# A change to a kernel

A Trainium2 kernel in Tile for eight cores. Each change is traced through the code before it is run; then its result is given, and at the end why.

## The inputs

From the reference program:

~~~python
kernel_name = 'mk_seq_postln_d1_jaxref_r8_26aad3'
_drawn_inputs = setup_float32
def setup_float32(seed: int=0):
    np.random.seed(seed)
    _w = jnp.asarray
    def _L0_attn_setup():
        import jax, jax.numpy as jnp
        import numpy as np
        import math
        NUM_HEADS = 8
        D_HEAD = 128
        DEPTH = 1
        LAMBDA_INIT = 0.8 - 0.6 * math.exp(-0.3 * DEPTH)
        EPS = 1e-05
        key = jax.random.key(0)
        ks = jax.random.split(key, 10)
        B, N, D = (2, 256, 128)
        s = 0.02
        return {'X': jax.random.normal(ks[0], (B, N, D), jnp.float32), 'Wq': jax.random.normal(ks[1], (2 * D_HEAD * NUM_HEADS, D), jnp.float32) * s, 'Wk': jax.random.normal(ks[2], (2 * D_HEAD * NUM_HEADS, D), jnp.float32) * s, 'Wv': jax.random.normal(ks[3], (2 * D_HEAD * NUM_HEADS, D), jnp.float32) * s, 'Wo': jax.random.normal(ks[4], (D, 2 * D_HEAD * NUM_HEADS), jnp.float32) * s, 'lambda_q1': jax.random.normal(ks[5], (NUM_HEADS, D_HEAD), jnp.float32) * 0.1, 'lambda_k1': jax.random.normal(ks[6], (NUM_HEADS, D_HEAD), jnp.float32) * 0.1, 'lambda_q2': jax.random.normal(ks[7], (NUM_HEADS, D_HEAD), jnp.float32) * 0.1, 'lambda_k2': jax.random.normal(ks[8], (NUM_HEADS, D_HEAD), jnp.float32) * 0.1, 'rms_scale': jnp.ones((2 * D_HEAD,), jnp.float32)}
    _L0_attn_in = _L0_attn_setup()
    def _L0_ffn_setup():
        import jax, jax.numpy as jnp
        import numpy as np
        NUM_EXPERTS = 8
        EXPERT_CAPACITY = 2.0
        key = jax.random.key(0)
        k1, k2, k3, k4 = jax.random.split(key, 4)
        B, T, C, H, E = (4, 512, 128, 512, NUM_EXPERTS)
        x = jax.random.normal(k1, (B, T, C), jnp.float32)
        gate_w = jax.random.normal(k2, (C, E), jnp.float32) * 0.02
        w1 = jax.random.normal(k3, (E, C, H), jnp.float32) * 0.02
        w2 = jax.random.normal(k4, (E, H, C), jnp.float32) * 0.02
        return {'x': x, 'gate_w': gate_w, 'w1': w1, 'w2': w2}
    _L0_ffn_in = _L0_ffn_setup()
    _d = {'L0_attn_X': _L0_attn_in['X'], 'L0_attn_Wq': _L0_attn_in['Wq'], 'L0_attn_Wk': _L0_attn_in['Wk'], 'L0_attn_Wv': _L0_attn_in['Wv'], 'L0_attn_Wo': _L0_attn_in['Wo'], 'L0_attn_lambda_q1': _L0_attn_in['lambda_q1'], 'L0_attn_lambda_k1': _L0_attn_in['lambda_k1'], 'L0_attn_lambda_q2': _L0_attn_in['lambda_q2'], 'L0_attn_lambda_k2': _L0_attn_in['lambda_k2'], 'L0_attn_rms_scale': _L0_attn_in['rms_scale'], 'L0_ffn_gate_w': _L0_ffn_in['gate_w'], 'L0_ffn_w1': _L0_ffn_in['w1'], 'L0_ffn_w2': _L0_ffn_in['w2']}
    _x0 = _d['L0_attn_X']
    _d['L0_attn_X'] = jax.random.normal(jax.random.fold_in(jax.random.key(0), 1), (2, 1024, 128), dtype=_x0.dtype)
    del _x0
    return _d
def setup_float32(seed=0):
    import zlib
    import numpy as np
    out = dict(_drawn_inputs(seed))
    spreads = {'L0_attn_rms_scale': (1.0, 0.2)}
    factors = {'L0_attn_lambda_k2': 3.025, 'L0_ffn_gate_w': 5.373, 'L0_ffn_w1': 4.805, 'L0_ffn_w2': 4.739}
    for name, (base, spread) in spreads.items():
        noise = np.random.default_rng([zlib.crc32(name.encode()), seed]).standard_normal(out[name].shape)
        drawn = base * np.exp(spread * noise) if base else spread * noise
        out[name] = jnp.asarray(drawn.astype(out[name].dtype))
    for name, factor in factors.items():
        out[name] = (out[name] * factor).astype(out[name].dtype)
    return out
def setup_inputs():
    return {k: jnp.asarray(v).astype(jnp.bfloat16) for k, v in setup_float32(0).items()}
~~~

## The kernel

This version passes the check below.

~~~python
import math
import concourse.bass as bass
from concourse import mybir
from concourse.libnrt import PhysicalAddress, get_dma_mask_from_physical, logical_to_physical_core_id
from concourse.masks import make_identity
F32 = mybir.dt.float32
F16 = mybir.dt.float16
BF = mybir.dt.bfloat16
ALU = mybir.AluOpType
ACTF = mybir.ActivationFunctionType
ENG = mybir.EngineType
LAMBDA_INIT = 0.8 - 0.6 * math.exp(-0.3)
SCALE = 1.0 / math.sqrt(128.0)
EPS = 1e-5
GROUP = [list(range(8))]
ROUNDS = 4
CAND = 32
S_MIN = 1.0
S_MAX = 32768.0
def input_shard_spec():
    return {"L0_attn_X": ("core_a", None, None)}
def kernel(tc, ins, outs):
    nc = tc.nc
    with tc.manual_schedule(engines={ENG.PE, ENG.Activation, ENG.DVE, ENG.Pool, ENG.SP}):
        kernel_body(tc, nc, ins, outs)
def kernel_body(tc, nc, ins, outs):
    X = ins["L0_attn_X"]
    out = outs[0]
    with tc.sbuf_pool(name="cst", bufs=1) as cst, tc.sbuf_pool(
        name="work", bufs=3
    ) as work, tc.psum_pool(name="pM", bufs=1) as pM:
        wqo = cst.tile([128, 2, 128], BF, name="wqo")
        wko = cst.tile([128, 2, 128], BF, name="wko")
        wvo = cst.tile([128, 2, 128], BF, name="wvo")
        woo = cst.tile([128, 128, 2], BF, name="woo")
        wq0 = cst.tile([128, 2, 128], BF, name="wq0")
        wk0 = cst.tile([128, 2, 128], BF, name="wk0")
        xk = cst.tile([128, 8, 128], BF, name="xk")
        w1 = cst.tile([128, 8, 512], BF, name="w1")
        w2 = cst.tile([128, 8, 4, 128], BF, name="w2")
        gw = cst.tile([128, 8], BF, name="gw")
        gs = cst.tile([128, 2], BF, name="gs")
        lam4 = cst.tile([8, 4, 128], BF, name="lam4")
        Wq, Wk, Wv, Wo = (ins["L0_attn_W" + c] for c in "qkvo")
        pairs = "(p j) d -> p j d"
        z = cst.tile([128, 2, 128], F32, name="z")
        warm = cst.tile([128, 512], BF, name="warm")
        idb = cst.tile([128, 128], BF, name="idb")
        nc.scalar.dma_start(out=xk[:], in_=X[0].rearrange("(p t) d -> p t d", t=8))
        pid_sp = nc.sync.partition_id()
        hrow = bass.ds(pid_sp * 256, 256)
        nc.scalar.dma_start(out=wq0[:], in_=Wq[0:256, :].rearrange(pairs, j=2))
        nc.scalar.dma_start(out=wk0[:], in_=Wk[0:256, :].rearrange(pairs, j=2))
        nc.vector.memset(warm[:], 0.0)
        make_identity(nc, idb[:])
        nc.scalar.preload_act_table_set("natural_log_exp_and_others")
        nc.sync.dma_start(out=wqo[:], in_=Wq[hrow, :].rearrange(pairs, j=2))
        nc.sync.dma_start(out=wko[:], in_=Wk[hrow, :].rearrange(pairs, j=2))
        nc.sync.dma_start(out=gw[:], in_=ins["L0_ffn_gate_w"][:, :])
        nc.sync.dma_start(out=gs[:], in_=ins["L0_attn_rms_scale"].rearrange("(p j) -> p j", j=2))
        nc.sync.dma_start(out=woo[:], in_=Wo[:, hrow].rearrange("d (p j) -> d p j", j=2))
        nc.sync.dma_start(out=wvo[:], in_=Wv[hrow, :].rearrange(pairs, j=2))
        for i, n in enumerate(("lambda_q1", "lambda_k1", "lambda_q2", "lambda_k2")):
            nc.sync.dma_start(out=lam4[:, i], in_=ins["L0_attn_" + n][:, :])
        idf = cst.tile([128, 128], F32, name="idf")
        idh = cst.tile([128, 136], F16, name="idh")
        onesf = cst.tile([128, 128], F32, name="onesf")
        onesb = cst.tile([128, 128], BF, name="onesb")
        onesh = cst.tile([128, 128], F16, name="onesh")
        mhalf = cst.tile([128, 2], F32, name="mhalf")
        epst = cst.tile([128, 1], F32, name="epst")
        xk1 = cst.tile([128, 8, 130], BF, name="xk1")
        nc.vector.memset(onesb[:], 1.0)
        nc.vector.memset(onesf[:], 1.0)
        nc.vector.memset(onesh[:], 1.0)
        nc.vector.memset(mhalf[:], -0.5)
        nc.vector.memset(epst[:], EPS)
        nc.vector.memset(xk1[:, :, 128:130], 1.0)
        ci = cst.tile([128, CAND], mybir.dt.int32, name="ci")
        cand = cst.tile([128, ROUNDS, CAND], F32, name="cand")
        step = cst.tile([128, ROUNDS, CAND], F32, name="step")
        nc.vector.tensor_copy(idf[:], idb[:])
        nc.vector.tensor_copy(idh[:, 0:128], idb[:])
        nc.gpsimd.tensor_copy(xk1[:, 0:4, 0:128], xk[:, 0:4])
        nc.gpsimd.tensor_copy(xk1[:, 4:8, 0:128], xk[:, 4:8])
        allo = cst.tile([128, 2, 2, 4, 128], BF, name="allo")
        xoT = cst.tile([128, 256], BF, name="xoT")
        xT = cst.tile([128, 8, 128], BF, name="xT")
        M0 = cst.tile([128, 256], F16, name="M0")
        ownM = cst.tile([128, 256], F16, name="ownM")
        ownG = cst.tile([128, 264], F16, name="ownG")
        allM = cst.tile([128, 8, 256], F16, name="allM")
        allG = cst.tile([128, 8, 264], F16, name="allG")
        QT = cst.tile([128, 8, 512], F16, name="QT")
        nlam = cst.tile([128, 8], F32, name="nlam")
        acc = cst.tile([128, 2, 136], F32, name="acc")
        gsf = cst.tile([128, 2], F32, name="gsf")
        gwc = cst.tile([128, 8], F32, name="gwc")
        gwl = cst.tile([128, 8], F16, name="gwl")
        woT = cst.tile([128, 2, 136], F16, name="woT")
        rall = cst.tile([128, 8, 2, 2], F32, name="rall")
        okc = cst.tile([128, 1], F32, name="okc")
        flag = cst.tile([1, 1], mybir.dt.int32, name="flag")
        pid = nc.vector.partition_id()
        pid_pool = nc.gpsimd.partition_id()
        own_x = xk[:].rearrange("p (j c) d -> p j c d", j=2)[:, :, bass.ds(pid % 4, 1)].rearrange("p j o d -> p j (o d)")
        x1 = cst.tile([128, 2, 128], F32, name="x1")
        x1b = cst.tile([128, 2, 128], BF, name="x1b")
        x1lo = cst.tile([128, 2, 128], BF, name="x1lo")
        x1T = cst.tile([128, 256], BF, name="x1T")
        p = cst.tile([128, 2, 8], F32, name="p")
        pall = cst.tile([128, 8, 16], F32, name="pall")
        tall = cst.tile([128, 8, 2], F32, name="tall")
        wm = cst.tile([128, 2, 8], F32, name="wm")
        st = cst.tile([128, 2, 6], F32, name="st")
        mv = cst.tile([128, 2, 2], F32, name="mv")
        rstd = cst.tile([128, 2], F32, name="rstd")
        fin = cst.tile([128, 2, 128], BF, name="fin")
        def rstd_of(j):
            nc.scalar.activation(rstd[:, j : j + 1], mv[:, j, 1:2], ACTF.Ln, bias=epst[:])
            nc.scalar.activation(rstd[:, j : j + 1], rstd[:, j : j + 1], ACTF.Exp, scale=-0.5)
        mxn = cst.tile([128, 2], F32, name="mxn")
        gd = cst.tile([128, 2, 8], F32, name="gd")
        se = cst.tile([128, 2], F32, name="se")
        pe = cst.tile([128, 2, 8], F32, name="pe")
        def gate_max(j):
            nc.vector.tensor_reduce(mxn[:, j : j + 1], acc[:, j, 128:136], axis=mybir.AxisListType.X, op=ALU.max)
        def gate_sub(j):
            nc.vector.tensor_scalar(gd[:, j], acc[:, j, 128:136], mxn[:, j : j + 1], None, op0=ALU.subtract)
        def gate_exp(j):
            nc.scalar.activation(
                pe[:, j], gd[:, j], ACTF.Exp, scale=rstd[:, j : j + 1], accum_out=se[:, j : j + 1]
            )
        def x1b_of(j):
            nc.vector.tensor_scalar(
                x1b[:, j], acc[:, j, 0:128], mv[:, j, 0:1], rstd[:, j : j + 1], op0=ALU.subtract, op1=ALU.mult
            )
        def x1T_of(j, t):
            nc.tensor.transpose(t[:], x1b[:, j], idb[:])
            nc.vector.tensor_copy(x1T[:, j * 128 : j * 128 + 128], t[:])
        def gate_p(j):
            nc.vector.reciprocal(se[:, j : j + 1], se[:, j : j + 1])
            nc.vector.tensor_scalar(p[:, j], pe[:, j], se[:, j : j + 1], None, op0=ALU.mult)
        ve = cst.tile([128, 1], F32, name="ve")
        gt = cst.tile([128, 8], F32, name="gt")
        gq = cst.tile([128, 8], F32, name="gq")
        def gate_half(j):
            nc.vector.tensor_scalar(
                gd[:, j], acc[:, j, 128:136], mxn[:, j : j + 1], 0.5, op0=ALU.subtract, op1=ALU.mult
            )
        def rstd_pool(j):
            nc.vector.tensor_scalar(ve[:], mv[:, j, 1:2], EPS, None, op0=ALU.add)
            nc.gpsimd.tensor_tensor(rstd[:, j : j + 1], ve[:], mhalf[:, 0:1], op=ALU.pow)
        def gate_tanh(j):
            nc.scalar.activation(gt[:], gd[:, j], ACTF.Tanh, scale=rstd[:, j : j + 1])
            nc.vector.tensor_scalar(gq[:], gt[:], -1.0, 1.0, op0=ALU.mult, op1=ALU.add)
            nc.vector.reciprocal(gq[:], gq[:])
            nc.vector.scalar_tensor_tensor(
                out=pe[:, j], in0=gt[:], scalar=1.0, in1=gq[:], op0=ALU.add, op1=ALU.mult, accum_out=se[:, j : j + 1]
            )
        EARLY = 8
        SOON = (1, 2, 3, 4, 0, 5)
        hps = {}
        hts = {}
        def f1_mm(e, j, half=None):
            if (e, j) not in hps:
                pool, tag = (pM, "mB") if (e, j) == (0, 0) else (py, "Y") if j == 0 and 4 <= e < 7 else (ph, "h")
                hps[e, j] = pool.tile([128, 4, 128], F32, tag=tag, name="h")
            for k in range(4) if half is None else (2 * half, 2 * half + 1):
                nc.tensor.matmul(
                    hps[e, j][:, k], lhsT=w1[:, e, bass.ds(k, 128, 4)], rhs=x1T[:, j * 128 : j * 128 + 128],
                    start=True, stop=True,
                )
        def f1_gelu(e, j):
            hts[e, j] = work.tile([128, 4, 128], BF, tag="hT", bufs=16, name="hT")
            nc.scalar.activation(hts[e, j][:], hps[e, j][:], ACTF.Gelu)
        def norm(rs, lam, us, js, P):
            t1 = {}
            for j in js:
                nc.vector.reciprocal(rs[:, j], us[j][:, :, 128])
            for j in js:
                t1[j] = work.tile([128, 128], F32, tag="t1%d" % j, name="t1")
                nc.vector.tensor_scalar(
                    t1[j][:], us[j][:, 1, 0:128], rs[:, j, 1:2], lam, op0=ALU.mult, op1=ALU.mult
                )
            for j in js:
                nc.vector.scalar_tensor_tensor(
                    out=P[:, j], in0=us[j][:, 0, 0:128], scalar=rs[:, j, 0:1], in1=t1[j][:],
                    op0=ALU.mult, op1=ALU.add,
                )
        def fmisc(shape, dt):
            v = hps[2, 0][:].rearrange("p k n -> p (k n)").bitcast(dt)
            if len(shape) == 2:
                return v[:, 0 : shape[1]]
            return v[:, 0 : shape[1] * shape[2]].rearrange("p (a b) -> p a b", a=shape[1])
        def safe_attention(x1p):
            with tc.sbuf_pool(name="fb", bufs=1) as fb:
                nc.scalar.preload_act_table_set("natural_log_exp_and_others")
                xTf = fb.tile([128, 8, 128], F32, name="xTf")
                xoTf = fb.tile([128, 256], F32, name="xoTf")
                nc.vector.tensor_copy(xTf[:], xT[:])
                nc.vector.tensor_copy(xoTf[:], xoT[:])
                nc.vector.tensor_copy(acc[:, :, 0:128], own_x)
                t = fmisc([128, 2, 8], F32)
                for j in range(2):
                    nc.tensor.matmul(
                        t[:, j], lhsT=xoTf[:, j * 128 : j * 128 + 128], rhs=gwc[:], start=True, stop=True
                    )
                nc.vector.tensor_copy(acc[:, :, 128:136], t[:])
                with tc.For_i(0, 8, 1) as h:
                    rows = bass.ds(h * 256, 256)
                    wq = fb.tile([128, 2, 128], BF, tag="wq", name="wq")
                    wk = fb.tile([128, 2, 128], BF, tag="wk", name="wk")
                    nc.sync.dma_start(out=wq[:], in_=Wq[rows, :].rearrange("(m p) d -> p m d", m=2))
                    nc.sync.dma_start(out=wk[:], in_=Wk[rows, :].rearrange("(m p) d -> p m d", m=2))
                    us = fb.tile([128, 2, 2, 129], F32, tag="us", name="us")
                    with tc.For_i(0, 2, 1) as m:
                        wqm = fb.tile([128, 128], BF, tag="wqm", name="wqm")
                        wkm = fb.tile([128, 128], BF, tag="wkm", name="wkm")
                        nc.vector.tensor_copy(wqm[:], wq[:, bass.ds(m, 1)].rearrange("p o d -> p (o d)"))
                        nc.vector.tensor_copy(wkm[:], wk[:, bass.ds(m, 1)].rearrange("p o d -> p (o d)"))
                        Mf = fb.tile([128, 128], F32, tag="Mf", name="Mf")
                        Qf = fb.tile([128, 128], F32, tag="Qf", name="Qf")
                        t = fmisc([128, 128], F32)
                        nc.tensor.matmul(t[:], lhsT=wqm[:], rhs=wkm[:], start=True, stop=True)
                        nc.vector.tensor_copy(Mf[:], t[:])
                        with tc.For_i(0, 2, 1) as j:
                            xj = fb.tile([128, 128], F32, tag="xj", name="xj")
                            nc.vector.tensor_copy(xj[:], xoTf[:, bass.ds(j * 128, 128)])
                            t = fmisc([128, 128], F32)
                            nc.tensor.matmul(t[:], lhsT=Mf[:], rhs=xj[:], start=True, stop=True)
                            nc.vector.tensor_copy(Qf[:], t[:])
                            s = [hps[k, 0][:].rearrange("p k n -> p (k n)") for k in (0, 3)]
                            for k in range(2):
                                nc.tensor.matmul(
                                    s[k], lhsT=Qf[:],
                                    rhs=xTf[:, 4 * k : 4 * k + 4].rearrange("p t q -> p (t q)"), start=True, stop=True,
                                )
                            mx2 = fb.tile([128, 2], F32, tag="mx2", name="mx2")
                            mx = fb.tile([128, 1], F32, tag="mx", name="mx")
                            e = fb.tile([128, 8, 128], F16, tag="e", name="fe")
                            eT = fb.tile([128, 8, 128], F16, tag="eT", name="feT")
                            for k in range(2):
                                nc.vector.tensor_reduce(mx2[:, k : k + 1], s[k], axis=mybir.AxisListType.X, op=ALU.max)
                            nc.vector.tensor_reduce(mx[:], mx2[:], axis=mybir.AxisListType.X, op=ALU.max)
                            nc.vector.tensor_scalar(mx[:], mx[:], -SCALE, None, op0=ALU.mult)
                            for k in range(2):
                                nc.scalar.activation(
                                    e[:, 4 * k : 4 * k + 4].rearrange("p t q -> p (t q)"), s[k], ACTF.Exp, scale=SCALE,
                                    bias=mx[:],
                                )
                            t = fmisc([128, 8, 128], F16)
                            for k in range(8):
                                nc.tensor.transpose(t[:, k], e[:, k], idh[:, 0:128])
                            nc.vector.tensor_copy(eT[:], t[:])
                            u = fmisc([128, 129], F32)
                            for k in range(8):
                                nc.tensor.matmul(
                                    u[:], lhsT=eT[:, k], rhs=xk1[:, k, 0:129], start=(k == 0), stop=(k == 7)
                                )
                            nc.vector.tensor_copy(us[:, bass.ds(j, 1), bass.ds(m, 1)].rearrange("p o m f -> p (o m f)"), u[:])
                    P = fb.tile([128, 2, 128], F16, tag="P", name="fP")
                    PT = fb.tile([128, 2, 128], F16, tag="PT", name="fPT")
                    ss = fb.tile([128, 2], F32, tag="ss", name="fss")
                    junk = fb.tile([128, 128], F32, tag="junk", name="fjunk")
                    rs = fb.tile([128, 2, 2], F32, tag="rs", name="frs")
                    lam = fb.tile([128, 1], F32, tag="lam", name="flam")
                    nc.vector.tensor_copy(lam[:], nlam[:, bass.ds(h, 1)])
                    norm(rs, lam[:], [us[:, j] for j in range(2)], (0, 1), P)
                    t = fmisc([128, 2, 128], F16)
                    for j in range(2):
                        nc.tensor.transpose(t[:, j], P[:, j], idh[:, 0:128])
                    nc.vector.tensor_copy(PT[:], t[:])
                    for j in range(2):
                        gn = fmisc([128, 264], F32)
                        nc.tensor.matmul(
                            gn[:], lhsT=PT[:, j], rhs=allG[:, bass.ds(h, 1)].rearrange("p o f -> p (o f)"),
                            start=True, stop=True,
                        )
                        nc.vector.tensor_tensor_reduce(
                            out=junk[:], in0=gn[:, 0:128], in1=P[:, j], scale=1.0 / 256, scalar=EPS,
                            op0=ALU.mult, op1=ALU.add, accum_out=ss[:, j : j + 1],
                        )
                        nc.scalar.activation(ss[:, j : j + 1], ss[:, j : j + 1], ACTF.Ln)
                        nc.scalar.activation(ss[:, j : j + 1], ss[:, j : j + 1], ACTF.Exp, scale=-0.5)
                        nc.vector.scalar_tensor_tensor(
                            out=acc[:, j], in0=gn[:, 128:264], scalar=ss[:, j : j + 1], in1=acc[:, j],
                            op0=ALU.mult, op1=ALU.add,
                        )
                for j in range(2):
                    nc.vector.bn_stats(st[:, j], acc[:, j, 0:128])
                    nc.vector.bn_aggr(mv[:, j], st[:, j])
                for j in range(2):
                    gate_max(j)
                    gate_sub(j)
                    rstd_of(j)
                    x1b_of(j)
                    gate_exp(j)
                    gate_p(j)
                    if j:
                        nc.tensor.transpose(x1p[:], x1b[:, j], idb[:])
                    else:
                        x1T_of(j, fmisc([128, 128], BF))
                nc.scalar.preload_act_table_set("gelu_and_others")
                for e in SOON:
                    for k in range(4):
                        nc.tensor.matmul(
                            hps[2, 0][:, k], lhsT=w1[:, e, bass.ds(k, 128, 4)], rhs=x1T[:, 0:128], start=True, stop=True
                        )
                    nc.scalar.activation(hts[e, 0][:], hps[2, 0][:], ACTF.Gelu)
                for e in range(EARLY):
                    if e not in SOON:
                        f1_mm(e, 0)
        def misc(shape, dt, tag="mA", name="misc"):
            return pM.tile(shape, dt, tag=tag, name=name)
        with tc.psum_pool(name="pS", bufs=3) as pS, tc.psum_pool(name="pU", bufs=3) as pU:
            def heat(n, cols=512):
                t = pU.tile([128, 512], F32, tag="U", name="heat") if cols == 256 else misc([128, 512], F32, "mA")
                for _ in range(n):
                    nc.tensor.matmul(t[:, 0:cols], lhsT=warm[:, 0:128], rhs=warm[:, 0:cols], start=True, stop=True)
            def maps(dst, wq, wk, ts):
                for j in range(2):
                    for m in range(2):
                        nc.tensor.matmul(
                            ts[m][:], lhsT=wq[m * 64 : m * 64 + 64, j], rhs=wk[m * 64 : m * 64 + 64, j],
                            start=(j == 0), stop=(j == 1),
                        )
                nc.scalar.copy(dst[:, 0:128], ts[0][:])
                nc.vector.tensor_copy(dst[:, 128:256], ts[1][:])
            def own_maps():
                maps(ownM, wqo, wko, [pU.tile([128, 128], F32, tag="U", name="pmap") for _ in range(2)])
            def own_gate():
                nc.vector.tensor_copy(gsf[:], gs[:])
                t = misc([128, 8], F32, tag="mB", name="pgm")
                nc.tensor.matmul(t[:], lhsT=onesb[:], rhs=gw[:], start=True, stop=True)
                nc.vector.scalar_tensor_tensor(
                    out=gwc[:], in0=t[:], scalar=-1.0 / 128, in1=gw[:], op0=ALU.mult, op1=ALU.add
                )
                nc.vector.tensor_copy(idh[:, 128:136], gwc[:])
            def own_wo():
                t = misc([128, 2, 136], F32, tag="mA", name="pwo")
                for j in range(2):
                    nc.tensor.matmul(t[:, j], lhsT=woo[:, :, j], rhs=idh[:], start=True, stop=True)
                for j in range(2):
                    nc.vector.tensor_scalar(
                        woT[:, j], t[:, j], gsf[:, j : j + 1], 1.0 - LAMBDA_INIT, op0=ALU.mult, op1=ALU.mult
                    )
            def own_gn():
                t = misc([128, 264], F32, tag="mB", name="pgn")
                for j in range(2):
                    nc.tensor.matmul(t[:, 0:128], lhsT=wvo[:, j], rhs=wvo[:, j], start=(j == 0), stop=(j == 1))
                for j in range(2):
                    nc.tensor.matmul(t[:, 128:264], lhsT=wvo[:, j], rhs=woT[:, j], start=(j == 0), stop=(j == 1))
                nc.vector.tensor_copy(ownG[:], t[:])
            pid_pe = nc.tensor.partition_id()
            heat(7, 256)
            tq = pS.tile([128, 2, 128], BF, tag="S", name="pxo")
            for j in range(2):
                nc.tensor.transpose(
                    tq[:, j], xk[:, bass.ds(pid_pe % 4 + 4 * j, 1), :].rearrange("p o d -> p (o d)"), idb[:]
                )
            nc.vector.tensor_copy(xoT[:], tq[:].rearrange("p j q -> p (j q)"))
            tk = [pS.tile([128, 4, 128], BF, tag="S", name="pxk") for _ in range(2)]
            def keys(k0):
                for k in (k0, k0 + 1):
                    nc.tensor.transpose(tk[k0 // 4][:, k % 4], xk[:, k], idb[:])
            keys(0)
            nc.scalar.copy(xT[:, 0:2], tk[0][:, 0:2])
            maps(M0, wq0, wk0, [misc([128, 128], F32, tag=tag, name="pmap") for tag in ("mA", "mB")])
            own_maps()
            def emit_q(h, src):
                if h == 0:
                    for m, eng in ((0, nc.vector.tensor_copy), (1, nc.scalar.copy)):
                        t = misc([128, 256], F32, tag="mA" if m == 0 else "mB", name="pq0")
                        nc.tensor.matmul(
                            t[:], lhsT=src[:, m * 128 : m * 128 + 128], rhs=xoT[:], start=True, stop=True
                        )
                        eng(QT[:, h, m * 256 : m * 256 + 256], t[:])
                    return
                t = pS.tile([128, 512], F32, tag="S", name="pq")
                for m in range(2):
                    nc.tensor.matmul(
                        t[:, m * 256 : m * 256 + 256], lhsT=src[:, m * 128 : m * 128 + 128], rhs=xoT[:],
                        start=True, stop=True,
                    )
                nc.vector.tensor_copy(QT[:, h], t[:])
            emit_q(0, M0)
            keys(2)
            nc.scalar.copy(xT[:, 2:4], tk[0][:, 2:4])
            keys(4)
            keys(6)
            nc.vector.tensor_copy(xT[:, 4:8], tk[1][:])
            ls = cst.tile([8, 2], F32, name="ls")
            le = cst.tile([8, 2], F32, name="le")
            def lam_a():
                pr = work.tile([8, 128], F32, name="pr")
                for i in range(2):
                    nc.vector.tensor_tensor_reduce(
                        out=pr[:], in0=lam4[:, 2 * i], in1=lam4[:, 2 * i + 1], scale=1.0, scalar=0.0,
                        op0=ALU.mult, op1=ALU.add, accum_out=ls[:, i : i + 1],
                    )
                nc.scalar.activation(le[:], ls[:], ACTF.Exp)
                nc.vector.tensor_tensor(gwl[:], gwc[:], idh[:, 128:136], op=ALU.subtract)
            def lam_b():
                nl8 = cst.tile([8, 1], F32, name="nl8")
                nc.vector.scalar_tensor_tensor(
                    out=nl8[:], in0=le[:, 1:2], scalar=-LAMBDA_INIT, in1=le[:, 0:1], op0=ALU.add, op1=ALU.subtract
                )
                dl = cst.tile([8, 8], F32, name="dl")
                nc.vector.tensor_scalar(dl[:], idf[0:8, 0:8], nl8[:], None, op0=ALU.mult)
                return dl
            def lam_c(dl):
                t = misc([128, 3, 8], F32, name="plam")
                nc.tensor.matmul(t[:, 0], lhsT=onesf[0:8, :], rhs=dl[:], start=True, stop=True)
                for j in range(2):
                    for k, g in enumerate((idh[:, 128:136], gwl[:])):
                        nc.tensor.matmul(
                            t[:, 1 + j], lhsT=xoT[:, j * 128 : j * 128 + 128], rhs=g, start=(k == 0), stop=(k == 1),
                        )
                nc.vector.tensor_copy(nlam[:], t[:, 0])
                nc.vector.tensor_copy(acc[:, :, 128:136], t[:, 1:3])
                nc.vector.tensor_copy(acc[:, :, 0:128], own_x)
            U = {}
            E = {}
            PP = {}
            def unit_of(i):
                j, r = divmod(i - 8, 28)
                return 1 + r // 4, j, r % 4
            def qk(i):
                s = pS.tile([128, 512], F32, tag="S", name="S")
                if i < 8:
                    nc.tensor.matmul(s[:], lhsT=xT[:, i], rhs=QT[:, 0], start=True, stop=True)
                else:
                    h, j, u = unit_of(i)
                    qv = QT[:, h].rearrange("p (m j q) -> p m j q", m=2, j=2)[:, :, j]
                    for k in range(2):
                        nc.tensor.matmul(
                            s[:, k * 256 : k * 256 + 256].rearrange("p (m q) -> p m q", m=2),
                            lhsT=xT[:, 2 * u + k], rhs=qv, start=True, stop=True,
                        )
                e = work.tile([128, 4, 128], F16, tag="E", bufs=8, name="E")
                nc.scalar.activation(e[:].rearrange("p a q -> p (a q)"), s[:], ACTF.Exp, scale=SCALE)
                E[i] = e
            def pv(i):
                if i < 8:
                    h, u = 0, i
                    todo = [(j, m, i, m * 2 + j) for j in range(2) for m in range(2)]
                else:
                    h, j, u = unit_of(i)
                    todo = [(j, m, 2 * u + k, k * 2 + m) for k in range(2) for m in range(2)]
                if u == 0:
                    for j in sorted({x[0] for x in todo}):
                        U[h, j] = pU.tile([128, 2, 129], F32, tag="U", name="U")
                e = E.pop(i)
                for j, m, k, a in todo:
                    nc.tensor.matmul(
                        U[h, j][:, m], lhsT=e[:, a], rhs=xk1[:, k, 0:129],
                        start=(k == 0 and m == 0), stop=(k == 7 and m == 1), skip_group_check=True,
                    )
            def u_norm(h, j):
                P = work.tile([128, 2, 128], F16, tag="P", name="P")
                norm(rall[:, h], nlam[:, h : h + 1], {j: U[h, j][:]}, (j,), P)
                PP[h, j] = [P[:, j]]
            def u_t(h, j, tag="mA", eng=nc.scalar.copy):
                tp = (py if tag == "Y" else pM).tile([128, 128], F16, tag=tag, name="tp")
                nc.tensor.transpose(tp[:], PP[h, j][0], idh[:, 0:128])
                PT = work.tile([128, 128], F16, tag="PT", name="PT")
                eng(PT[:], tp[:])
                PP[h, j].append(PT)
            def u_gn(h, j, tag="mB"):
                if (h, j) in ((0, 1), (5, 1)):
                    gn = pU.tile([128, 264], F32, tag="U", name="gn")
                elif tag == "Y":
                    gn = py.tile([128, 264], F32, tag="Y", name="gn")
                else:
                    gn = misc([128, 264], F32, tag=tag, name="gn")
                nc.tensor.matmul(gn[:], lhsT=PP[h, j][1][:], rhs=allG[:, h], start=True, stop=True)
                PP[h, j].append(gn)
            def u_ss(h, j, eng="pool"):
                eng = "act" if (h, j) == (5, 1) else eng
                P, PT, gn = PP[h, j]
                ss = work.tile([128, 1], F32, tag="ss", name="ss")
                junk = work.tile([128, 128], F32, tag="junk", name="junk")
                nc.vector.tensor_tensor_reduce(
                    out=junk[:], in0=gn[:, 0:128], in1=P, scale=1.0 / 256, scalar=EPS,
                    op0=ALU.mult, op1=ALU.add, accum_out=ss[:],
                )
                PP[h, j].append(ss)
                if eng == "pool":
                    u_r(h, j, eng)
            def u_r(h, j, eng="act"):
                ss = PP[h, j].pop()
                r = work.tile([128, 1], F32, tag="r", name="r")
                if eng == "pool":
                    nc.gpsimd.tensor_tensor(r[:], ss[:], mhalf[:, 0:1], op=ALU.pow)
                else:
                    nc.scalar.activation(r[:], ss[:], ACTF.Ln)
                    nc.scalar.activation(r[:], r[:], ACTF.Exp, scale=-0.5)
                PP[h, j].append(r)
            def u_acc(h, j):
                P, PT, gn, r = PP[h, j]
                nc.vector.scalar_tensor_tensor(
                    out=acc[:, j], in0=gn[:, 128:264], scalar=r[:], in1=acc[:, j], op0=ALU.mult, op1=ALU.add,
                )
            UNITS = [(0, 0), (0, 1)] + [(h, j) for j in range(2) for h in range(1, 8)]
            STAGES = {}
            def at(i, f, k):
                STAGES.setdefault(i, []).append((f, UNITS[k]))
            for k in range(16):
                e = 4 * k + 6
                n, t, g, a = e, e + 5, e + 7, e + 9
                if k < 2:
                    n, t, g, a = ((12, 14, 16, 19), (14, 18, 20, 22))[k]
                if k == 13:
                    t, g, a = 61, 63, 99
                for slot, fs in ((n, (u_norm,)), (t, (u_t,)), (g, (u_gn, u_ss)), (a, (u_acc,))):
                    if slot < 64:
                        for f in fs:
                            at(slot, f, k)
            NT = 64
            LAG = 3
            for i in range(NT):
                qk(i)
                if i == 1:
                    own_gate()
                if i == 2:
                    own_wo()
                if i == 4:
                    own_gn()
                    with tc.collective(replica_groups=GROUP, shared_outs=[allM[:], allG[:]], sems=2) as cc:
                        rm, rg = cc.sems
                        cc.remote_dma_broadcast_einops(allM[:], ownM[:], remote_sem=rm, repeat="R p f -> S p R f")
                        cc.remote_dma_broadcast_einops(allG[:], ownG[:], remote_sem=rg, repeat="R p f -> S p R f")
                        cc.wait_inc(rm, 16, acquire=[allM[:]])
                        cc.wait_inc(rg, 16, acquire=[allG[:]])
                    nc.gpsimd.iota(ci[:], [[1, CAND]], base=1, channel_multiplier=0)
                    for r in range(ROUNDS):
                        nc.gpsimd.tensor_scalar(cand[:, r], ci[:], float(CAND) ** -(r + 1), None, op0=ALU.mult)
                        nc.gpsimd.memset(step[:, r], float(CAND) ** -(r + 1))
                    nc.gpsimd.memset(allo[:], 0.0)
                if i == 7:
                    lam_a()
                if i == 9:
                    dl = lam_b()
                if i == 11:
                    lam_c(dl)
                if i >= LAG:
                    pv(i - LAG)
                for f, (h, j) in STAGES.get(i, ()):
                    f(h, j)
                if i == 5:
                    emit_q(1, allM[:, 1])
                if i >= 9 and i % 4 == 1 and i < 33:
                    emit_q((i - 1) // 4, allM[:, (i - 1) // 4])
                if i == 48:
                    nc.vector.bn_stats(st[:, 0], acc[:, 0, 0:128])
                    gate_max(0)
                if i == 49:
                    nc.vector.bn_aggr(mv[:, 0], st[:, 0])
                    gate_sub(0)
                if i == 50:
                    rstd_of(0)
                if i == 51:
                    x1b_of(0)
                    gate_exp(0)
                if i == 53:
                    x1T_of(0, misc([128, 128], BF, tag="mA", name="x1p"))
                    gate_p(0)
                if i % 4 < 2 and i >= 36:
                    for _ in range(3):
                        nc.vector.memset(z[0:1, 0, 0:1], 0.0)
                if i == 12:
                    nc.vector.memset(w1[0:1, 0, 0:1], 0.0)
                    nc.vector.memset(w2[0:1, 0, 0, 0:1], 0.0)
                    nc.sync.dma_start(out=w1[:], in_=ins["L0_ffn_w1"].rearrange("e c h -> c e h"))
                    nc.sync.dma_start(out=w2[:], in_=ins["L0_ffn_w2"].rearrange("e (p k) c -> p e k c", k=4))
            pv(NT - 3)
            pv(NT - 2)
            pv(NT - 1)
            u_t(6, 1)
            nc.scalar.preload_act_table_set("gelu_and_others")
            u_r(5, 1, "pool")
            u_norm(7, 1)
            u_gn(6, 1)
        with tc.psum_pool(name="ph", bufs=3, reuse_waits="tile") as ph, tc.psum_pool(
            name="py", bufs=3, reuse_waits="tile"
        ) as py:
            f1_mm(1, 0)
            u_t(7, 1, "Y")
            f1_gelu(1, 0)
            u_ss(6, 1, "act")
            u_r(6, 1, "pool")
            u_acc(5, 1)
            f1_mm(2, 0)
            f1_gelu(2, 0)
            f1_mm(3, 0)
            f1_gelu(3, 0)
            u_gn(7, 1, "Y")
            f1_mm(4, 0)
            f1_gelu(4, 0)
            okr = work.tile([128, 32], F32, name="okr")
            rv = rall[:].rearrange("p h j m -> p (h j m)")
            nc.vector.tensor_scalar(okr[:], rv, 1.0 / S_MAX, None, op0=ALU.is_ge)
            nc.vector.scalar_tensor_tensor(
                out=okr[:], in0=rv, scalar=1.0 / S_MIN, in1=okr[:], op0=ALU.is_le, op1=ALU.mult, accum_out=okc[:]
            )
            okp = misc([1, 1], F32, tag="mA", name="okp")
            nc.tensor.matmul(okp[:], lhsT=okc[:], rhs=onesf[:, 0:1], start=True, stop=True)
            u_ss(7, 1, "act")
            u_r(7, 1, "pool")
            u_acc(6, 1)
            nc.vector.tensor_scalar(flag[:], okp[:], 128 * 32 - 0.5, None, op0=ALU.is_lt)
            u_acc(7, 1)
            f1_mm(0, 0)
            f1_gelu(0, 0)
            nc.vector.bn_stats(st[:, 1], acc[:, 1, 0:128])
            nc.vector.bn_aggr(mv[:, 1], st[:, 1])
            rstd_pool(1)
            gate_max(1)
            gate_half(1)
            unsafe = nc.values_load(flag[0:1, 0:1], min_val=0, max_val=1)
            f1_mm(5, 0)
            f1_gelu(5, 0)
            f1_mm(6, 0)
            f1_mm(7, 0)
            heat(3)
            x1b_of(1)
            gate_tanh(1)
            gate_p(1)
            x1p = misc([128, 128], BF, tag="mA", name="x1p")
            nc.tensor.transpose(x1p[:], x1b[:, 1], idb[:])
            with tc.If(unsafe > 0, preferred_fallthrough_block=True):
                safe_attention(x1p)
            nc.vector.tensor_copy(x1T[:, 128:256], x1p[:])
            with tc.collective(replica_groups=GROUP, shared_outs=[pall[:]], sems=1) as cc:
                (recv,) = cc.sems
                cc.remote_dma_broadcast_einops(
                    pall[:], p[:].rearrange("p j e -> p (j e)"), remote_sem=recv, repeat="R p f -> S p R f"
                )
                cc.wait_inc(recv, 16, acquire=[pall[:]])
            Y, YT = {}, {}
            TILES = (
                (((0, 0), (1, 0), (2, 0)), "Y"),
                (((3, 0), (4, 0)), "Y"),
                (((5, 0), (6, 0), (7, 0), (0, 1)), "Y"),
                (((1, 1), (2, 1), (3, 1), (4, 1)), "h"),
                (((5, 1), (6, 1), (7, 1)), "h"),
            )
            def f2(e, j, half):
                if (e, j) not in Y:
                    es, tag = next((es, tag) for es, tag in TILES if (e, j) in es)
                    pool = py if tag == "Y" else ph
                    t = pool.tile([128, len(es), 128], F32, tag=tag, name="Y")
                    for k, x in enumerate(es):
                        YT[x] = t[:, k:]
                        Y[x] = t[:, k]
                y = Y[e, j]
                for k in (2 * half, 2 * half + 1):
                    nc.tensor.matmul(y, lhsT=hts[e, j][:, k], rhs=w2[:, e, k], start=(k == 0), stop=(k == 3))
            resid = {}
            base = {}
            kks = {}
            cmps = {}
            later = {}
            def probs(b, i):
                return pall[:].rearrange("p r (j e) -> p (r j) e", j=2)[:, 8 * b : 8 * b + 8, bass.ds(i, 1)]
            def search_cmp(r, b):
                cmp = cmps[b] = work.tile([128, 8, CAND], F16, tag="cmp%d" % b, name="cmp")
                cd = cand[:, r].unsqueeze(1).to_broadcast([128, 8, CAND])
                if r < 2:
                    v = probs(b, pid).to_broadcast([128, 8, CAND])
                else:
                    v = resid[b][:].unsqueeze(2).to_broadcast([128, 8, CAND])
                if r == 0:
                    nc.vector.tensor_tensor(cmp[:], v, cd, op=ALU.is_ge)
                    return
                k = kks[b]
                o = 1 - b
                if o in later:
                    ro, ko = later.pop(o)
                    new = work.tile([128, 8], F32, tag="resid%d" % o, name="resid")
                    old = probs(o, pid).rearrange("p k o -> p (k o)") if ro == 1 else resid[o][:]
                    nc.vector.tensor_scalar(new[:], old, ko[:], None, op0=ALU.subtract)
                    resid[o] = new
                nc.vector.scalar_tensor_tensor(
                    out=cmp[:], in0=v, scalar=k[:], in1=cd, op0=ALU.subtract, op1=ALU.is_ge
                )
                if r + 1 < ROUNDS:
                    later[b] = (r, k)
                if r == 1:
                    base[b] = k
                else:
                    ks = work.tile([128, 1], F32, tag="ks%d" % b, name="ks")
                    nc.gpsimd.tensor_tensor(ks[:], k[:], base[b][:], op=ALU.add)
                    base[b] = ks
            def search_cnt(r, b):
                cmp = cmps[b]
                cnt = misc([128, CAND], F32, "m" + "AB"[b])[:]
                for k in range(8):
                    nc.tensor.matmul(cnt, lhsT=onesh[:], rhs=cmp[:, k], start=(k == 0), stop=(k == 7))
                kk = kks[b] = work.tile([128, 1], F32, tag="kk%d" % b, bufs=ROUNDS, name="kk")
                cj = work.tile([128, CAND], F32, tag="cj", name="cj")
                nc.vector.scalar_tensor_tensor(
                    out=cj[:], in0=cnt, scalar=255.5, in1=step[:, r], op0=ALU.is_ge, op1=ALU.mult, accum_out=kk[:]
                )
                if r + 1 == ROUNDS:
                    nc.vector.tensor_tensor(thr2[:, b : b + 1], kk[:], base[b][:], op=ALU.add)
            thr2 = cst.tile([128, 2], F32, name="thr2")
            def thresholds():
                with tc.collective(replica_groups=GROUP, shared_outs=[tall[:]], sems=1) as cc:
                    (recv,) = cc.sems
                    cc.remote_dma_broadcast_einops(tall[:], thr2[:], remote_sem=recv, repeat="R p f -> S p R f")
                    cc.wait_inc(recv, 16, acquire=[tall[:]])
            def weights():
                tv = tall[:, :, bass.ds(pid // 4, 1)].rearrange("p e o -> p o e").to_broadcast([128, 2, 8])
                nc.vector.tensor_tensor(wm[:], p[:], tv, op=ALU.is_ge)
                nc.vector.tensor_tensor(wm[:], wm[:], p[:], op=ALU.mult)
            st2 = work.tile([128, 2, 6], F32, tag="st", name="st2")
            mv2 = work.tile([128, 2, 2], F32, tag="mv", name="mv2")
            rstd2 = work.tile([128, 2], F32, name="rstd2")
            zp, YW, begun = {}, {}, set()
            def weigh(j, es, eng):
                if j not in zp:
                    zp[j] = misc([128, 128], F32, "m" + "AB"[j])
                yw = work.tile([128, len(es), 128], BF, tag="yw", bufs=6, name="yw")
                for k, e in enumerate(es):
                    YW[e, j] = yw[:, k]
                if eng == "act":
                    for k, e in enumerate(es):
                        nc.scalar.activation(yw[:, k], Y[e, j], ACTF.Copy, scale=wm[:, j, e : e + 1])
                else:
                    nc.vector.tensor_tensor(
                        yw[:], YT[es[0], j][:, 0 : len(es)],
                        wm[:, j, es[0] : es[0] + len(es)].unsqueeze(2).to_broadcast([128, len(es), 128]), op=ALU.mult,
                    )
            def add_up(j, terms, last=False):
                for i, t in enumerate(terms):
                    nc.tensor.matmul(
                        zp[j][:], lhsT=idb[:], rhs=t, start=(j not in begun),
                        stop=(last and i == len(terms) - 1), skip_group_check=True,
                    )
                    begun.add(j)
            def ln_stats(j):
                nc.vector.bn_stats(st2[:, j], zp[j][:])
                nc.vector.bn_aggr(mv2[:, j], st2[:, j])
            def ln_rstd(j):
                nc.scalar.activation(
                    rstd2[:, j : j + 1], mv2[:, j, 1:2], ACTF.Abs_reciprocal_sqrt, bias=epst[:]
                )
            def ln_out(j):
                nc.vector.tensor_scalar(
                    fin[:, j], zp[j][:], mv2[:, j, 0:1], rstd2[:, j : j + 1], op0=ALU.subtract, op1=ALU.mult
                )
            for j in range(2):
                nc.gpsimd.tensor_scalar(
                    x1[:, j], acc[:, j, 0:128], mv[:, j, 0:1], rstd[:, j : j + 1], op0=ALU.subtract, op1=ALU.mult
                )
                nc.gpsimd.tensor_tensor(x1lo[:, j], x1[:, j], x1b[:, j], op=ALU.subtract)
            search_cmp(0, 0)
            search_cmp(0, 1)
            for e in range(EARLY):
                if e not in SOON:
                    f1_gelu(e, 0)
            n1, n2, n3 = 2 * EARLY, 0, 0
            for c in "yyyyyyyyyyyyffcffycffycffycffycffycffycffycyyyyyyyyyyyyy":
                if c == "f":
                    f1_mm(n1 // 2 % 8, n1 // 16, n1 % 2)
                    if n1 % 2:
                        f1_gelu(n1 // 2 % 8, n1 // 16)
                    n1 += 1
                elif c == "c":
                    r, b = divmod(n3, 2)
                    search_cnt(r, b)
                    n3 += 1
                    if r + 1 < ROUNDS:
                        search_cmp(r + 1, b)
                    if n3 == 2 * ROUNDS:
                        thresholds()
                elif c == "y":
                    j, e = divmod(n2 // 2, 8)
                    f2(e, j, n2 % 2)
                    n2 += 1
            nc.scalar.preload_act_table_set("abs_reciprocal_sqrt_and_small")
            weights()
            weigh(0, (0, 1, 2), "dve")
            weigh(0, (5, 6, 7), "act")
            weigh(0, (3, 4), "dve")
            weigh(1, (0,), "act")
            weigh(1, (1, 2), "dve")
            for j in range(2):
                add_up(j, (x1b[:, j], x1lo[:, j]))
            add_up(0, [YW[e, 0] for e in (0, 1, 2, 3, 4, 5, 6, 7)], True)
            nc.vector.bn_stats(st2[:, 0], zp[0][:])
            weigh(1, (3, 4), "dve")
            weigh(1, (5, 6, 7), "act")
            add_up(1, [YW[e, 1] for e in range(8)], True)
            nc.vector.bn_aggr(mv2[:, 0], st2[:, 0])
            ln_rstd(0)
            nc.vector.bn_stats(st2[:, 1], zp[1][:])
            ln_out(0)
            nc.vector.bn_aggr(mv2[:, 1], st2[:, 1])
            ln_rstd(1)
            ln_out(1)
        parts = [(j, slice(0, 128)) for j in range(2)]
        with tc.collective(replica_groups=GROUP, shared_outs=[allo[:]], sems=len(parts)) as cc:
            for arm in tc.SwitchCoreId([ENG.Pool]):
                rank = arm.logical % 8
                chip = [
                    PhysicalAddress.from_phys(
                        logical_to_physical_core_id(arm.logical - rank + r, arm.node_id_4), node_id=arm.node_id_4
                    )
                    for r in range(8)
                ]
                masks = [get_dma_mask_from_physical(c.phys, chip[0].phys) for c in chip]
                for (j, part), sem in zip(parts, cc.sems):
                    cc.remote_dma(
                        allo[part, rank // 4, j, rank % 4], fin[part, j], remote_sem=sem, pid=chip[0].pnc,
                        routing_id=chip[0].rid, dma_engine_mask=masks[rank],
                    )
                if rank == 0:
                    for (j, part), sem in zip(parts, cc.sems):
                        cc.wait_inc(sem, sum(bin(m).count("1") for m in masks), acquire=[allo[part, :, j]])
        rows = out.rearrange("b (p j c) d -> p b j (c d)", j=2, c=4)
        for i, (j, part) in enumerate(parts):
            eng = nc.scalar if i % 2 else nc.sync
            eng.dma_start(out=rows[part, :, j], in_=allo[part, :, j].rearrange("p b c d -> p b (c d)"))
~~~

## The check

Each version is built for the chip and then run in the instruction-level simulator with its race detector on. The run must end, and the outputs must be finite and agree with the reference within bounds. A version can fail by a data race, a semaphore race, a deadlock, NaN or inf, wrong values, a read of memory that it has not written, or a refusal by the build. The simulator fills memory that was never written with NaN and refuses most reads of bytes that still belong to an earlier tile. Tile gives a tile its slot at its first write; tiles of one tag take their slots in the order in which the code first writes them, while other ready work may be reordered; a deadlock over slots is found when the kernel is built.

## Change 1, to the kernel above

~~~diff
--- before.py
+++ after.py
@@ -79,6 +79,8 @@
         ci = cst.tile([128, CAND], mybir.dt.int32, name="ci")
         cand = cst.tile([128, ROUNDS, CAND], F32, name="cand")
         step = cst.tile([128, ROUNDS, CAND], F32, name="step")
+        candl = cst.tile([128, CAND + 1], F32, name="candl")
+        stepl = [cst.tile([128, CAND + 1], F32, name="stepl") for _ in range(2)]
         nc.vector.tensor_copy(idf[:], idb[:])
         nc.vector.tensor_copy(idh[:, 0:128], idb[:])
         nc.gpsimd.tensor_copy(xk1[:, 0:4, 0:128], xk[:, 0:4])
@@ -537,6 +539,10 @@
                     for r in range(ROUNDS):
                         nc.gpsimd.tensor_scalar(cand[:, r], ci[:], float(CAND) ** -(r + 1), None, op0=ALU.mult)
                         nc.gpsimd.memset(step[:, r], float(CAND) ** -(r + 1))
+                    nc.gpsimd.memset(candl[:, CAND:], -4.0)
+                    nc.gpsimd.tensor_copy(candl[:, 0:CAND], cand[:, ROUNDS - 1])
+                    for t in stepl:
+                        nc.gpsimd.memset(t[:], float(CAND) ** -ROUNDS)
                     nc.gpsimd.memset(allo[:], 0.0)
                 if i == 7:
                     lam_a()
@@ -665,12 +671,13 @@
             def probs(b, i):
                 return pall[:].rearrange("p r (j e) -> p (r j) e", j=2)[:, 8 * b : 8 * b + 8, bass.ds(i, 1)]
             def search_cmp(r, b):
-                cmp = cmps[b] = work.tile([128, 8, CAND], F16, tag="cmp%d" % b, name="cmp")
-                cd = cand[:, r].unsqueeze(1).to_broadcast([128, 8, CAND])
+                n = CAND + (r + 1 == ROUNDS)
+                cmp = cmps[b] = work.tile([128, 8, n], F16, tag="cmp%d%d" % (b, n), name="cmp")
+                cd = (cand[:, r] if n == CAND else candl[:]).unsqueeze(1).to_broadcast([128, 8, n])
                 if r < 2:
-                    v = probs(b, pid).to_broadcast([128, 8, CAND])
+                    v = probs(b, pid).to_broadcast([128, 8, n])
                 else:
-                    v = resid[b][:].unsqueeze(2).to_broadcast([128, 8, CAND])
+                    v = resid[b][:].unsqueeze(2).to_broadcast([128, 8, n])
                 if r == 0:
                     nc.vector.tensor_tensor(cmp[:], v, cd, op=ALU.is_ge)
                     return
@@ -690,21 +697,22 @@
                 if r == 1:
                     base[b] = k
                 else:
-                    ks = work.tile([128, 1], F32, tag="ks%d" % b, name="ks")
+                    ks = work.tile([128, 1], F32, tag="ks%d" % b, name="ks") if r + 1 < ROUNDS else stepl[b][:, CAND:]
                     nc.gpsimd.tensor_tensor(ks[:], k[:], base[b][:], op=ALU.add)
                     base[b] = ks
             def search_cnt(r, b):
                 cmp = cmps[b]
-                cnt = misc([128, CAND], F32, "m" + "AB"[b])[:]
+                last = r + 1 == ROUNDS
+                n = CAND + last
+                cnt = misc([128, n], F32, "m" + "AB"[b])[:]
                 for k in range(8):
                     nc.tensor.matmul(cnt, lhsT=onesh[:], rhs=cmp[:, k], start=(k == 0), stop=(k == 7))
-                kk = kks[b] = work.tile([128, 1], F32, tag="kk%d" % b, bufs=ROUNDS, name="kk")
-                cj = work.tile([128, CAND], F32, tag="cj", name="cj")
+                kk = kks[b] = None if last else work.tile([128, 1], F32, tag="kk%d" % b, bufs=ROUNDS, name="kk")
+                cj = work.tile([128, n], F32, tag="cj%d" % n, name="cj")
                 nc.vector.scalar_tensor_tensor(
-                    out=cj[:], in0=cnt, scalar=255.5, in1=step[:, r], op0=ALU.is_ge, op1=ALU.mult, accum_out=kk[:]
-                )
-                if r + 1 == ROUNDS:
-                    nc.vector.tensor_tensor(thr2[:, b : b + 1], kk[:], base[b][:], op=ALU.add)
+                    out=cj[:], in0=cnt, scalar=255.5, in1=stepl[b][:] if last else step[:, r], op0=ALU.is_ge,
+                    op1=ALU.mult, accum_out=thr2[:, b : b + 1] if last else kk[:],
+                )
             thr2 = cst.tile([128, 2], F32, name="thr2")
             def thresholds():
                 with tc.collective(replica_groups=GROUP, shared_outs=[tall[:]], sems=1) as cc:
~~~

### Trace

1. The hunks, in order.
   - Hunk 1: in pool `cst` (`bufs=1`) adds `candl` [128, 33] F32, and two [128, 33] F32 tiles made by one list comprehension, both `name="stepl"` and with no `tag=`.
   - Hunk 2: at `i == 4`, on Pool, fills `candl` (column 32 = -4.0, columns 0 to 31 from `cand[:, 3]`) and sets each `stepl` tile to 32^-4.
   - Hunk 3: `search_cmp` uses width n = 33 in round 3, tags `cmp032`, `cmp033`, `cmp132`, `cmp133`, and takes `candl` in place of `cand[:, 3]`.
   - Hunk 4: the round-3 `ks` becomes `stepl[b][:, 32:33]`. `search_cnt` in round 3 uses 33 PSUM columns, reads `stepl[b]`, accumulates straight into `thr2[:, b]`, and drops the final DVE add and `kk`.

2. Arithmetic of the extra column. In round 3 the compare is `(v - k) >= cd`, where `v` is a residue of a softmax probability and `k` is the round-2 digit sum, at most 32·32^-3. Both are far below 4 in magnitude, so column 32 with `cd = -4` always gives 1. Eight matmuls with `onesh` over 128 partitions then give 1024 in that column, and 1024 >= 255.5 gives 1. It is multiplied by `stepl[b][:, 32]`, the base. Columns 0 to 31 give the last digit in steps of 2^-20. All sums are multiples of 2^-20 of order 1, exact in F32. So `thr2` equals the old `kk + base`.

3. Does base hold the right sum? Round 1 has `base[b] = k` (the digit of round 0). Round 2 adds the round-1 digit into a `work` tile. Round 3 computes `ks = k + base`, with `k` the round-2 digit, into `stepl[b][:, 32:33]`. The fourth digit comes from columns 0 to 31. Four digits in all; correct. `kks[b] = None` is set only by the last `search_cnt`, and no `search_cmp` follows it, because of `if r + 1 < ROUNDS`. Nothing reads the None.

4. Operand legality. The new Pool instructions touch SBUF only. The `scalar_tensor_tensor` has `cnt` in PSUM as its one PSUM tensor and `stepl[b]` in SBUF, within the Trainium skill's rule of at most one PSUM tensor input for a VectorE instruction. `cmp[:, k]` starts at k·66 bytes, a multiple of the F16 size, so it is element-aligned. `cnt` is 132 bytes, within a 2 KiB bank. `thr2` is assigned before the first call of `search_cnt`, so the closure resolves.

5. Who writes `candl` before its read? `nc.gpsimd.memset(candl[:, CAND:], -4.0)` and the copy from `cand[:, ROUNDS - 1]`, which the loop just above has written on Pool. Each Q7 core works on its own partitions, and source and destination partitions match here. The DVE read in round 3 is a tracked dependency on these writes. This closes.

6. Does the loop name `t` clobber anything? In `kernel_body`, `t` is otherwise used in the `STAGES` loop, which is over by `i == 4`, and the helpers have their own local `t`. No effect.

7. Space. `cmp` goes from one width to two per `b`: about 3·528 bytes more for each of two tags. `cj` adds 3·132 bytes, and the constants about 400. Roughly 4 KiB; small.

8. Do the two `stepl` tiles have different memory? The line is `stepl = [cst.tile([128, CAND + 1], F32, name="stepl") for _ in range(2)]`. Without a tag, as here, the tag defaults to the tile's name, and tiles of one tag share the pool's `bufs` slots unless they set their own `bufs`. Here the name is "stepl" both times, and `cst` is opened with `bufs=1`. So the two tiles share one slot. Every other untagged `cst` tile has a name of its own. The other list-made pairs, such as `tk` with `tag="S"`, draw on `pS` with `bufs=3`, so two live tiles fit there. Here two live tiles have one slot.

9. Walk the slot by hand. At `i == 4` the Pool stream runs `for t in stepl: nc.gpsimd.memset(t[:], ...)`.
   - Trip 0: `stepl[0]` is first written and takes the only slot.
   - Trip 1: `stepl[1]` is first written and needs that slot, which frees when all accessors of `stepl[0]` are done.
   - The accessors of `stepl[0]` include `nc.gpsimd.tensor_tensor(ks[:], k[:], base[b][:], op=ALU.add)` in `search_cmp(3, 0)`, then the DVE read `in1=stepl[b][:]` in `search_cnt(3, 0)`. Both come in the search loop, far after `i == 4`.

10. Can the late accesses run first? The kernel runs under `tc.manual_schedule` with Pool among its engines, so Pool's stream is taken to stay as written. The `tensor_tensor` on `stepl[0]` then stands behind the memset of `stepl[1]`, which waits for the release of `stepl[0]`. Even with Pool reordering, the search needs `cand` and `pall`, and `wait_inc(recv, 16, acquire=[pall[:]])` and the whole body come after that memset in the code. The memset waits for an instruction behind itself: a cycle. It depends on no timing.

11. Could it instead be a read of stale bytes? That would need the second memset to take the slot while the first tile is still to be read. The slot is given only after release, so the cycle comes first, when the build looks for it.

12. Weighing. The arithmetic, shapes, operands and write-before-read order of the new threshold step all close. The fault is the pair of live `stepl` tiles under one default tag in a `bufs=1` pool: the second memset at `i == 4` waits for a release that lies behind it. The residual doubt is whether an untagged tile with a repeated explicit name gets a slot of its own. The stated default says it shares. The forecast is a deadlock over slots, found when the kernel is built.

Verdict before the run: it deadlocks (chance of passing: 17 in 100).

### Result

The version deadlocked.

~~~text
concourse.bass_interp.DeadlockException: Deadlock detected!
Tile stepl_160 (needed by I-324, InstMemset from kernel.py::545) is waiting for a slot of tag 'stepl' (without tag= or offset=, a tile's tag is its name) of pool 'cst' (bufs=1); all of that tag's slots are held by stepl_159.
Tile gn_568 (needed by I-569, InstMatmult from kernel.py::479) is waiting for a slot of tag 'mB' of pool 'pM' (bufs=1); all of that tag's slots are held by gn_490.
If the tiles on a line above must be live at the same time, raise bufs= for their tag or give some of them another tag.
Core 0, ins I-325, InstMemset from kernel.py::546 deadlocked waiting for instruction I-324, InstMemset from kernel.py::545 to start in instruction I-325
Core 0, ins I-496, InstTensorTensor from kernel.py::497 deadlocked waiting for instruction I-325, InstMemset from kernel.py::546 to start in instruction I-496
Core 0, ins I-538, InstTensorScalarPtr from kernel.py::504 deadlocked waiting for instruction I-496, InstTensorTensor from kernel.py::497 to complete in instruction I-538
Core 0, ins I-556, InstCustomDveAnt from kernel.py::486 deadlocked waiting for instruction I-538, InstTensorScalarPtr from kernel.py::504 to start in instruction I-556
Core 0, ins I-558, InstTensorTensor from kernel.py::497 deadlocked waiting for instruction I-556, InstCustomDveAnt from kernel.py::486 to complete in instruction I-558
Core 0, ins I-558, InstTensorTensor from kernel.py::497 deadlocked waiting for instruction I-496, InstTensorTensor from kernel.py::497 to start in instruction I-558
Core 0, ins I-572, InstCustomDveAnt from kernel.py::486 deadlocked waiting for instruction I-569, InstMatmult from kernel.py::479 to complete in instruction I-572
Core 0, ins I-572, InstCustomDveAnt from kernel.py::486 deadlocked waiting for instruction I-556, InstCustomDveAnt from kernel.py::486 to start in instruction I-572
[cut]
~~~

## Trying a fix

Steps 8 to 10 found this fault. The message's stepl_160, needed by I-324, InstMemset, is the second tile of the list, and stepl_159 is the first, holding the only slot of tag 'stepl' in pool 'cst' (bufs=1). The two tiles need different tags; the one list line supplies them.

~~~diff
--- before.py
+++ after.py
@@ -81,5 +81,5 @@
         step = cst.tile([128, ROUNDS, CAND], F32, name="step")
         candl = cst.tile([128, CAND + 1], F32, name="candl")
-        stepl = [cst.tile([128, CAND + 1], F32, name="stepl") for _ in range(2)]
+        stepl = [cst.tile([128, CAND + 1], F32, name="stepl%d" % b) for b in range(2)]
         nc.vector.tensor_copy(idf[:], idb[:])
         nc.vector.tensor_copy(idh[:, 0:128], idb[:])
~~~

Names stepl0 and stepl1 give each tile its own tag and slot in cst, so the second memset waits for nothing. The wait for gn_568 on tag 'mB' should go too, since gn_490's release waited behind that memset. The cost is one more 132-byte row, padded, besides the wider cmp tiles. The remaining risk is SBUF space or the 33-column operands in round 3; the trace's arithmetic and operand checks hold, so passing is likely. Chance of passing: 88 in 100.

The patched version passed the check.

The run confirms that a name per tile, hence a tag and slot per tile, removes the deadlock over slots; the stall over `gn_568` went with it. The patch cures the fault and gives up no part of the change, only a second padded row in `cst`. "The two tiles need different tags" is too strict: two buffers for the shared tag would serve, as the message offers. The patched version was not run on a chip.

## Why change 1 failed

The deciding rule is stated by the message itself: "without tag= or offset=, a tile's tag is its name". Without `tag=` or `offset=`, a repeated name therefore repeats the tag, and in a pool with `bufs=1` it leaves one slot for all tiles of that name unless they set their own `bufs`. Before the change the untagged `cst` tiles had names of their own, so each kept a slot for as long as it was needed.

On a chip. The build stops while the instructions are being ordered, so no program exists and nothing reaches a chip.

The trace in hindsight. The deciding steps are 8 to 10: one name, one slot, a second memset waiting for a tile whose readers come in round 3, and Pool's stream staying as written.

Step 8's remark that the other list-made pairs draw on `pS` is not exact: `own_maps` draws its pair on `pU`, also with `bufs=3`, and the pair for `M0` takes two tags of `pM`. The slot argument stands. Step 7's "about 400" for the constants gives each `stepl` tile a slot of its own. In change 1 the two share one, so the constants take 2·132 = 264 bytes before padding, and 396 only with the patch; the total stays roughly 4 KiB.

Step 10 took Pool's stream to stay as written; the message bears this out. Its "Even with Pool reordering" is unsupported: coming after the memset in the code is no dependency on it, so the cycle rests on Pool's order. The failing run settles step 12's doubt: a repeated explicit name does share a slot. The patched version's pass agrees with the arithmetic and operand checks of steps 2 to 4.

To carry over. When a change makes several tiles in a loop or comprehension with a fixed `name=` and no `tag=`, compare the number alive at once with the tag's number of buffers, which is the pool's `bufs` unless the tile sets its own. If there are too few, ask whether the last access that must free a slot is ordered behind the first write that waits for that slot.
